# A change to a kernel

A Trainium2 kernel in raw Bass. Each change is traced through the code before it is run; then its result is given, and at the end why.

## The inputs

The reference program's inputs, by name, type and shape:

~~~text
x: float32 [4, 1024, 256]
cond_1024: float32 [4, 256]
ctx_1024: float32 [4, 77, 256]
L0_xcond_w_ada: float32 [256, 2304]
L0_xcond_b_ada: float32 [2304]
L0_xcond_w_qkv: float32 [256, 768]
L0_xcond_b_qkv: float32 [768]
L0_xcond_w_so: float32 [256, 256]
L0_xcond_b_so: float32 [256]
L0_xcond_w_q: float32 [256, 256]
L0_xcond_b_q: float32 [256]
L0_xcond_w_kv: float32 [256, 512]
L0_xcond_b_kv: float32 [512]
L0_xcond_w_co: float32 [256, 256]
L0_xcond_b_co: float32 [256]
L0_xcond_w_m1: float32 [256, 2048]
L0_xcond_b_m1: float32 [2048]
L0_xcond_w_m2: float32 [1024, 256]
L0_xcond_b_m2: float32 [256]
L1_xcond_ln_gamma: float32 [256]
L1_xcond_ln_beta: float32 [256]
L1_xcond_Wq: float32 [256, 256]
L1_xcond_Wk: float32 [256, 256]
L1_xcond_Wv: float32 [256, 256]
L1_xcond_router_W: float32 [768, 3]
L1_xcond_router_b: float32 [3]
L1_xcond_e_w1: float32 [3, 768, 512]
L1_xcond_e_b1: float32 [3, 512]
L1_xcond_e_w2: float32 [3, 512, 256]
L1_xcond_e_b2: float32 [3, 256]
L1_xcond_gate_w1: float32 [768, 256]
L1_xcond_gate_b1: float32 [256]
L1_xcond_gate_w2: float32 [256, 256]
L1_xcond_gate_b2: float32 [256]
L1_xcond_out_w: float32 [256, 256]
L1_xcond_out_b: float32 [256]
~~~

## The kernel

This version passes the check below. Parts that the changes do not touch are left out, as marked.

~~~python
from contextlib import ExitStack
import concourse.bass as bass
from concourse import mybir
F32 = mybir.dt.float32
BF16 = mybir.dt.bfloat16
ALU = mybir.AluOpType
ACT = mybir.ActivationFunctionType
AX = mybir.AxisListType
P = 128
NB, L, C = 4, 1024, 256
CB = C // P
WIN, SHIFT = 128, 64
TILES = 2
UT = TILES * WIN
UNITS = L // UT
H, D = 16, 16
SLOTS, PAIR, PAR = 4, 2, 2
# ... lines 18 to 22 left out
E = 3
RH = 2 * C
RB = RH // P
W1N = E * RH + C
W1B = W1N // P
EPS0, EPS1 = 1e-6, 1e-5
# ... lines 29 to 43 left out
       for bank, jobs in enumerate(BANK_JOBS) for i, name in enumerate(jobs)}
COLS = {}
# ... lines 46 to 54 left out
BIAS = ["so", "co", "mo", "e0", "e1", "e2", "g2"]
# ... lines 56 to 60 left out
def bass_pixart_experts(nc, x, cond, ctx_in, w_ada, b_ada, w_qkv, b_qkv, w_so, b_so, w_q, b_q, w_kv, b_kv,
# ... lines 62 to 66 left out
    with ExitStack() as stack:
# ... lines 68 to 85 left out
        MT = sb("MT", [P, CB, C])
# ... lines 87 to 91 left out
        mods = sb("mods", [P, NB, 12])
# ... lines 93 to 103 left out
        modS = sb("modS", [P, 4])
# ... lines 105 to 116 left out
        xin = sb("xin", [P, TILES, C])
        x1 = sb("x1", [P, TILES, C])
        x2 = sb("x2", [P, TILES, C])
        xnA = sb("xnA", [P, TILES, C])
        xnB = sb("xnB", [P, TILES, C])
# ... lines 122 to 134 left out
        S = prob_or_scores[:, :].rearrange("p (t h c) -> p t h c", t=TILES, h=H)
# ... lines 136 to 141 left out
        M1 = sb("M1", [P, TILES, H, 8])
# ... lines 143 to 147 left out
        hE = gT[:, :, :].rearrange("p (a k) t -> p a k t", a=2)
# ... lines 149 to 164 left out
        ew2 = gT
# ... lines 166 to 182 left out
        stats = [sem(f"ln_stats{i}") for i in range(4)]
        rstds = [sem(f"ln_rstd{i}") for i in range(4)]
        normed = [sem(f"normed{i}") for i in range(4)]
# ... lines 186 to 193 left out
        cols_loaded, ada_loaded, rows_loaded, wa_loaded = sem("cols_loaded"), sem("ada_loaded"), sem("rows_loaded"), sem("wa_loaded")
        folded_loaded, anchor_loaded, ew2_loaded, wb_loaded = sem("folded_loaded"), sem("anchor_loaded"), sem("ew2_loaded"), sem("wb_loaded")
        consts, dve_step, init_full, init_read, init_tanh = sem("consts"), sem("dve_step"), sem("init_full"), sem("init_read"), sem("init_tanh")
        silu_ready, helpers_ready, prepared, prepared_b = sem("silu_ready"), sem("helpers_ready"), sem("prepared"), sem("prepared_b")
        fold_full, fold_read = sem("fold_full"), sem("fold_read")
        fullA, readA, doneA, gatedA = sem("prepA_full"), sem("prepA_read"), sem("prepA_done"), sem("gatedA")
        fullB, readB, doneB, gatedB = sem("prepB_full"), sem("prepB_read"), sem("prepB_done"), sem("gatedB")
        mod_ready = sem("mod_ready")
        stepA, stepB = sem("prepA_step"), sem("prepB_step")
        passed = sem("passed")
        rrow = sb("rrow", [NB, E])
# ... lines 205 to 207 left out
        def wait_drained(eng, name, u):
            bank, i, n = JOB[name]
            eng.wait_ge(drained[bank], u * n + (i + 2))
# ... lines 211 to 213 left out
        def alone(eng):
            eng.sem_inc(passed, 1)
        def bank_of(name):
            return psum[JOB[name][0]]
        HEADS = [(s, j, e) for s in range(SLOTS) for j in range(PAIR) for e in range(PAR)]
        def head(s, i):
            return 8 * (i // PAR) + 2 * s + i % PAR
        col_loads = [("ada", b_ada, 9 * CB), ("qkv", b_qkv, 3 * CB), ("q", b_q, CB), ("kv", b_kv, 2 * CB), ("m1", b_m1, 2 * HJ),
                     ("gamma", gamma, CB), ("beta", beta, CB), ("e_b1", e_b1.rearrange("e r -> (e r)"), E * RB),
                     ("gate_b1", gate_b1, CB), ("cond", cond.rearrange("b c -> (b c)"), NB * CB),
                     ("e_b2", e_b2.rearrange("e c -> (e c)"), E * CB)]
# ... lines 225 to 228 left out
        ew1 = [e_w1[e].rearrange("(k p) n -> p k n", p=P) for e in range(E)]
        gw1 = blocks(gate_w1)
        def part_loads(dst, part):
            k = slice(part * CB, (part + 1) * CB)
            return [(dst[:, :, e * RH:(e + 1) * RH], ew1[e][:, k, :]) for e in range(E)] + \
                   [(dst[:, :, E * RH:W1N], gw1[:, k, :])]
        cols_loads = [(colrows[COLS[n]:COLS[n] + k, :], v.rearrange("(k p) -> k p", p=P)) for n, v, k in col_loads]
        ada_loads = [(Wada[k], w_ada[k * P:(k + 1) * P, :]) for k in range(CB)]
        def every_batch(dst, v):
            return dst, rank1(v).to_broadcast([NB, v.shape[0]])
        rows_loads = [every_batch(ada[:, :, :].rearrange("b s c -> b (s c)"), b_ada)] + \
                     [every_batch(rows[:, i, :], v) for i, v in enumerate((b_so, b_co, b_m2))]
        wa_loads = [(Wso[:, :, :], blocks(w_so)), (Wco[:, :, :], blocks(w_co)), (Wqkv[:, :, :], blocks(w_qkv)),
                    (Wkv[:, :, :], blocks(w_kv)), (Wq2[:, :, :], blocks(w_q))]
        folded_loads = [every_batch(rrow[:, :], router_b), (out_row[:, :], rank1(out_b)), (rows[0:1, BIAS.index("g2"), :], rank1(gate_b2)),
                        (Rw[:, :, :], blocks(router_w)), (outw, blocks(out_w)), (wk_sb, blocks(wk1)), (wq_sb, blocks(wq1))]
        anchor_loads = part_loads(W1an, 2)
# ... lines 246 to 253 stand in the diff
        def _(sp):
# ... lines 255 to 261 stand in the diff
                at = ((u >> 2) & 3) * L
                uu = u & 3
                first = at + uu * UT + SHIFT
                return first, first + WIN, at + ((uu + 1) & 3) * UT
            def load_x(u):
                r0, r1, r2 = spans(u)
                sp.dma_start(xin[:, 0, :], x_rows[bass.ds(r0, WIN), :]).then_inc(x_loaded, 16)
                sp.dma_start(xin[0:SHIFT, 1, :], x_rows[bass.ds(r1, SHIFT), :]).then_inc(x_loaded, 16)
                sp.dma_start(xin[SHIFT:WIN, 1, :], x_rows[bass.ds(r2, SHIFT), :]).then_inc(x_loaded, 16)
            def store_y(u):
                r0, r1, r2 = spans(u)
                sp.wait_ge(y_ready, u + 1)
                alone(sp)
                sp.dma_start(out_rows[bass.ds(r0, WIN), :], acc[:, 0, :]).then_inc(y_stored, 16)
                sp.dma_start(out_rows[bass.ds(r1, SHIFT), :], acc[0:SHIFT, 1, :]).then_inc(y_stored, 16)
                sp.dma_start(out_rows[bass.ds(r2, SHIFT), :], acc[SHIFT:WIN, 1, :]).then_inc(y_stored, 16)
            def load_wm2():
# ... lines 279 to 301 stand in the diff
                load_ctx(b + 1)
                with sp.Fori(0, UNITS - 1) as r:
                    u = b * UNITS + r
                    wait_drained(sp, "so", u + 1)
                    alone(sp)
# ... lines 307 to 309 left out
                wait_full(sp, "mo", u)
                alone(sp)
                load_wm2()
                wait_drained(sp, "so", u + 1)
                alone(sp)
                load_x(u + 2)
                store_y(u)
            sp.wait_ge(wm2_loaded, 16 * (NB + 1))
            sp.wait_ge(y_stored, 48 * NB * UNITS + 16)
            sp.wait_ge(x_loaded, 48 * (NB * UNITS + 2))
            sp.wait_ge(ctx_loaded, 16 * (NB + 1))
        @block.tensor
        def _(pe):
            def prep_weights():
                pe.wait_ge(consts, 9)
                pe.wait_ge(cols_loaded, 16 * len(cols_loads))
                pe.transpose(psum[0][:, 0:NCOL], colrows[:, :], ident[0:NCOL, 0:NCOL]).then_inc(init_full, 1)
                pe.wait_ge(silu_ready, 1)
                pe.wait_ge(ada_loaded, 16 * CB)
# ... lines 329 to 334 left out
                pe.wait_ge(wa_loaded, 16 * len(wa_loads))
# ... lines 336 to 347 left out
            def fold_bank(name):
                n = FOLD_JOBS.index(name)
                if n == 0:
                    pe.wait_ge(init_read, 9)
                if n >= 3:
                    pe.wait_ge(fold_read, n - 2)
                return psum[5 + n % 3]
            def fold_gates(b):
                bk = fold_bank(f"G{b}")
                for g in range(2):
                    m = pe.matmul(bk[:, g * C:(g + 1) * C], onehot[:, b, :], ada[:, 3 * g + 2, :], start=True, stop=True)
                m.then_inc(fold_full, 1)
            def fold_mlp_gates(n):
                bk = fold_bank(f"M{n}")
                for i in range(2):
# ... lines 363 to 369 stand in the diff
                m.then_inc(fold_full, 1)
                bk = fold_bank("r1")
                pe.wait_ge(fold_read, FOLD_JOBS.index("r0") + 1)
                for b in range(NB):
                    m = pe.matmul(bk[:, b * E:(b + 1) * E], onehot[:, b, :], rrow[:, :], start=True, stop=True)
                m.then_inc(fold_full, 1)
            def fold_expert_biases():
                for name, es in (("b01", (0, 1)), ("b2", (2,))):
                    bk = fold_bank(name)
                    for e in es:
                        for k in range(CB):
                            col = COLS["e_b2"] + e * CB + k
                            m = pe.matmul(bk[0:1, (e % 2) * C:(e % 2 + 1) * C], cols[:, col:col + 1], outw[:, k, :],
# ... lines 383 to 388 stand in the diff
                        for h in range(CB):
                            m = pe.transpose(bk[:, h * C + k * P:h * C + (k + 1) * P], w[:, k, h * P:(h + 1) * P], ident[:, :])
                    m.then_inc(fold_full, 1)
            def fold_qk():
                bk = fold_bank("MT")
                pe.wait_ge(fold_read, FOLD_JOBS.index("wq") + 1)
                for c in range(CB):
                    for h in range(CB):
                        m = pe.matmul(bk[:, c * C:(c + 1) * C], wkT[:, h, c * P:(c + 1) * P], wqT[:, h, :], start=(h == 0), stop=(h == CB - 1))
                m.then_inc(fold_full, 1)
            def fold_anchor():
                bk = fold_bank("anchor")
                pe.wait_ge(anchor_loaded, 16 * len(anchor_loads))
                for n in range(W1B):
                    for k in range(CB):
                        m = pe.matmul(bk[:, n * NB:(n + 1) * NB], W1an[:, k, n * P:(n + 1) * P], condT[:, k, :],
                                      start=(k == 0), stop=(k == CB - 1))
                m.then_inc(fold_full, 1)
            def fold_turn_second(e):
                pe.wait_ge(ew2_loaded, 16 if e < 2 else 32)
                src = e * RB if e < 2 else 0
                for h in range(CB):
                    bk = fold_bank(f"t{e}{h}")
                    for k in range(RB):
                        m = pe.transpose(bk[:, k * P:(k + 1) * P], ew2[:, src + k, h * P:(h + 1) * P], ident[:, :])
                    m.then_inc(fold_full, 1)
            def fold_second(e):
                pe.wait_ge(fold_read, FOLD_JOBS.index(f"t{e}1") + 1)
                for k2 in range(RB // 2):
                    bk = fold_bank(f"p{e}{k2}")
                    for k in (2 * k2, 2 * k2 + 1):
                        for h in range(CB):
                            m = pe.matmul(bk[:, (k % 2) * C:(k % 2 + 1) * C], e2T[h][:, k * P:(k + 1) * P], outw[:, h, :],
                                          start=(h == 0), stop=(h == CB - 1))
                    m.then_inc(fold_full, 1)
# ... lines 424 to 440 left out
            def prep_b_context(b):
# ... lines 442 to 445 left out
                for c in range(CB):
                    for k in range(CB):
                        m = pe.matmul(psum[3][:, C + c * LC:C + (c + 1) * LC], MT[:, k, c * P:(c + 1) * P], ctxT[:, k, :],
                                      start=(k == 0), stop=(k == CB - 1))
                m.then_inc(fullB, 1)
            def prep_b_evidence(b, n):
                if n == 0:
                    pe.wait_ge(readB, b * 5 + 1)
# ... lines 454 to 462 left out
            def turn(name, src, u, sem_, per):
                wait_free(pe, name, u)
                bk = bank_of(name)
                for t in range(TILES):
                    pe.wait_ge(sem_, u * per + (t + 1))
                    for f in range(CB):
                        m = pe.transpose(bk[:, f * UT + t * P:f * UT + (t + 1) * P], src[:, t, f * P:(f + 1) * P], ident[:, :])
                m.then_inc(full[JOB[name][0]], 1)
# ... lines 471 to 492 left out
            def a_k(u):
                wait_drained(pe, "ln1", u)
# ... lines 495 to 515 left out
            def a_turn_probs(t, s, u):
                pe.wait_ge(probs, u * (TILES * SLOTS) + (t * SLOTS + s + 1))
# ... lines 518 to 521 left out
            def a_values(t, s, u):
                if s == 0:
                    wait_free(pe, f"pv{t}", u)
                wait_drained(pe, f"p{t}{s}", u)
                for i in range(HPS):
                    h = head(s, i)
                    m = pe.matmul(psum[4][:, h * DV:(h + 1) * DV], probT[:, s, i, :], va[:, t, h, :], start=True, stop=True)
                if s == SLOTS - 1:
                    m.then_inc(full[4], 1)
# ... lines 531 to 548 left out
            def a_cross_scores(t, s, u):
                if t == 0 and s == 0:
                    wait_drained(pe, "q2", u)
                wait_free(pe, f"c{t}{s}", u)
                r = slice(32 * s, 32 * s + 32)
                for j in range(PAIR):
                    m = pe.matmul(psum[s][:, j * PAR * LC:(j + 1) * PAR * LC].rearrange("p (e k) -> p e k", e=PAR),
                                  q2T[r, j, t * P:(t + 1) * P], kc[r, :, j, :], start=True, stop=True)
                m.then_inc(full[s], 1)
            def a_turn_picked(t, s, u):
                if s % 2 == 0:
                    pe.wait_ge(picked, u * (TILES * 2) + (2 * t + s // 2 + 1))
                wait_free(pe, f"y{t}{s}", u)
                for i in range(HPS):
                    m = pe.transpose(psum[s][0:LC, i * P:(i + 1) * P], Dx[:, t, s * HPS + i, :], ident[:, :])
                m.then_inc(full[s], 1)
            def a_cross_values(t, s, u):
                if s == 0:
                    wait_free(pe, f"xv{t}", u)
                wait_drained(pe, f"y{t}{s}", u)
                for i in range(HPS):
                    h = head(s, i)
                    m = pe.matmul(psum[4][:, h * DV:(h + 1) * DV], probT[0:LC, s, i, :], vc[:, h, :], start=True, stop=True)
                if s == SLOTS - 1:
                    m.then_inc(full[4], 1)
            def b_hidden(j, u):
                name = f"m{j}"
                if j == 0:
                    wait_drained(pe, "ln3", u)
# ... lines 578 to 594 left out
            def b_turn_normed(u):
                turn("ln4", xnB, u, normed[3], TILES)
            def b_proto_scores(u):
                wait_drained(pe, "ln4", u)
                wait_free(pe, "ps", u)
                for t in range(TILES):
                    for k in range(CB):
                        m = pe.matmul(psum[7][:, t * (LC + E):(t + 1) * (LC + E)], nxT[:, k, t * P:(t + 1) * P], GpR[:, k, :],
# ... lines 603 to 610 left out
            def b_router(u):
                wait_free(pe, "rt", u)
                for t in range(TILES):
                    m = pe.matmul(psum[7][:, t * E:(t + 1) * E], wT[:, t * P:(t + 1) * P], Vp[:, W1N:W1N + E], start=True, stop=True)
# ... lines 615 to 631 left out
            def b_second(e, blocks_, u):
                name = f"e{e}"
                for k in blocks_:
# ... lines 635 to 639 left out
                    for t in range(TILES):
                        m = pe.matmul(psum[7][:, t * C:(t + 1) * C], hE[:, e % 2, k, t * P:(t + 1) * P], W2p[:, e * RB + k, :],
                                      start=False, stop=(k == RB - 1), skip_group_check=True)
                    if k == RB - 1:
# ... lines 644 to 649 left out
            def first_unit(u):
# ... lines 651 to 656 left out
                a_v(0, u)
                a_v(1, u)
                context_values(0)
# ... lines 660 to 708 stand in the diff
                pe.wait_ge(wb_loaded, 16 * (len(wb_loads) + len(evidence_loads)))
                pe.wait_ge(prepared_b, 1)
            def both(ua, ub, first=None, last=None):
                a_k(ua)
                if first is not None:
                    for name in ("hg", "h21", "g2"):
                        wait_drained(pe, name, ub - 1)
                    alone(pe)
                    prep_b_context(first)
                if last is not None:
                    context_turned(last)
                a_q(ua)
                if first is not None:
                    prep_b_evidence(first, 0)
                    prep_b_evidence(first, 1)
                a_v(0, ua)
                if last is not None:
                    context_keys(last)
                if first is not None:
                    prep_b_evidence(first, 2)
# ... lines 729 to 734 stand in the diff
                a_scores(0, 2, ua)
                if first is not None:
                    pe.wait_ge(readB, first * 5 + 5)
# ... lines 738 to 744 stand in the diff
                b_hidden(1, ub)
                a_turn_probs(0, 2, ua)
                a_turn_probs(0, 3, ua)
# ... lines 748 to 750 left out
                if first is not None:
                    pe.wait_ge(gatedB, first * HJ + HJ)
# ... lines 753 to 757 left out
                a_values(0, 0, ua)
                a_values(0, 1, ua)
                b_hidden(4, ub)
                a_values(0, 2, ua)
                a_values(0, 3, ua)
# ... lines 763 to 768 left out
                a_values(1, 0, ua)
                a_values(1, 1, ua)
                b_down(4, ub)
                a_values(1, 2, ua)
                a_values(1, 3, ua)
                b_hidden(5, ub)
                a_turn_outputs("o1", on, "pv1", ua)
                if last is not None:
# ... lines 777 to 785 left out
                for s in range(SLOTS):
                    a_cross_scores(0, s, ua)
                a_cross_scores(1, 0, ua)
                a_cross_scores(1, 1, ua)
                b_turn_normed(ub)
                a_cross_scores(1, 2, ua)
                a_cross_scores(1, 3, ua)
                b_proto_scores(ub)
                b_first_nx("h00", 0, ub)
# ... lines 795 to 797 left out
                b_first_evidence("h00", 0, ub)
# ... lines 799 to 804 left out
                for s in range(SLOTS):
                    a_turn_picked(0, s, ua)
                b_first("h20", 2 * RH, ub)
                a_cross_values(0, 0, ua)
                a_cross_values(0, 1, ua)
# ... lines 810 to 836 left out
        def _(act):
            def copy_job(dst, name, u, view=None):
                wait_full(act, name, u)
                act.activation(dst, bank_of(name)[:, :] if view is None else view, ACT.Copy).then_inc(drained[JOB[name][0]], 1)
# ... lines 841 to 852 left out
            def a_modulate(name, mod, u):
                if name == "ln1":
                    act.wait_ge(mod_ready, u + 1)
# ... lines 856 to 867 left out
            def a_exp(t, s, u):
                wait_drained(act, f"s{t}{s}", u)
                act.activation(prob[:, s], prob[:, s], ACT.Exp, scale=float(D) ** -0.5).then_inc(probs, 1)
# ... lines 871 to 881 left out
            def a_cross_exp(t, half, u):
                act.wait_ge(shifted, u * (TILES * SLOTS) + (2 * (2 * t + half) + 2))
# ... lines 884 to 893 left out
            def b_tanh_first(name, dst, d0, n0, u):
                i = FIRST_ORDER.index(name)
# ... lines 896 to 901 left out
                for n in range(2):
                    o = dst[:, d0 + n, :]
# ... lines 904 to 908 left out
            def b_modulate(u):
                modulate(hB, "ln3", u, lambda f: modB[:, f:f + 1], lambda f: modB[:, CB + f:CB + f + 1])
# ... lines 911 to 925 left out
            def stage_a(u):
                a_modulate("ln1", modS, u)
                a_keys(u)
                a_copy_values(u)
                for s in range(SLOTS):
                    a_exp(0, s, u)
                for s in range(SLOTS):
                    a_copy_turned(0, s, u, "p")
                for s in range(SLOTS):
                    a_exp(1, s, u)
                for s in range(SLOTS):
# ... lines 937 to 940 left out
                for t in range(TILES):
                    for s in range(SLOTS):
                        a_copy_scores(t, s, u)
                for t in range(TILES):
                    a_cross_exp(t, 0, u)
                    a_cross_exp(t, 1, u)
                    for s in range(SLOTS):
                        a_copy_turned(t, s, u, "y", LC)
                a_copy_outputs("o2", oT2, u)
# ... lines 950 to 959 stand in the diff
                b_tanh_mlp(0, ub)
                a_exp(0, 3, ua)
                a_copy_values(ua)
# ... lines 963 to 967 left out
                for s in range(SLOTS):
                    a_exp(1, s, ua)
# ... lines 970 to 979 left out
                if last is not None:
# ... lines 981 to 983 left out
                for s in range(SLOTS):
# ... lines 985 to 992 left out
                b_tanh_first("h00", hE[:, 0], 0, 0, ub)
                b_route_exp(ub)
                b_tanh_first("h01", hE[:, 0], 2, 2, ub)
                a_cross_exp(0, 0, ua)
                b_tanh_first("h10", hE[:, 1], 0, 4, ub)
                a_cross_exp(0, 1, ua)
                b_tanh_first("h11", hE[:, 1], 2, 6, ub)
                for s in range(SLOTS):
                    a_copy_turned(0, s, ua, "y", LC)
                b_tanh_first("h20", hE[:, 0], 0, 8, ub)
                a_cross_exp(1, 0, ua)
                a_cross_exp(1, 1, ua)
                b_tanh_first("h21", hE[:, 0], 2, 10, ub)
                for s in range(SLOTS):
# ... lines 1007 to 1016 left out
            with act.Fori(0, NB) as b:
                both(b * UNITS + 1, b * UNITS, first=b)
# ... lines 1019 to 1023 left out
        def _(pool):
            def rstd_of(i, eps, u):
                pool.wait_ge(stats[i], u * 4 + 4)
                alone(pool)
                pool.tensor_scalar(vare[i][:, :], mv[i][:, :, 1], eps, None, ALU.add).then_inc(rstds[i], 1)
                pool.wait_ge(rstds[i], u * 2 + 1)
                pool.tensor_tensor(rstd[i][:, :], vare[i][:, :], neghalf[:, :], ALU.pow).then_inc(rstds[i], 1)
            def a_shift(t, s, u):
                pool.wait_ge(topk, u * TOPK_PER_UNIT + (topk_base(t, s) + HPS))
                g = slice(s * HPS, (s + 1) * HPS)
                pool.tensor_tensor(Dx[:, t, g, :], S[:, t, g, :], M1[:, t, g, 0:1].to_broadcast([P, HPS, LC]), ALU.subtract)\
                    .then_inc(shifted, 1)
            def gate_a(b):
                for n, (dst, w) in enumerate(((Wso_g, Wso), (Wco_g, Wco))):
                    for k in range(CB):
                        pool.tensor_tensor(dst[:, k, :], w[:, k, :], Gall[:, bass.ds((b & 3) * 3 + n, 1), :]
# ... lines 1040 to 1045 left out
            def cross(u):
                for t in range(TILES):
                    for s in range(SLOTS):
                        a_shift(t, s, u)
# ... lines 1050 to 1056 stand in the diff
                rstd_of(2, EPS0, ub)
                if first is not None:
                    gate_b(first)
                if last is not None:
                    wait_full(pool, "co", ub)
                    alone(pool)
                    gate_a(last)
                rstd_of(1, EPS0, ua)
                rstd_of(3, EPS1, ub)
# ... lines 1066 to 1071 left out
            pool.memset(va[:, :, :, :], 1.0).then_inc(consts, 1)
            pool.memset(vc[:, :, :], 1.0).then_inc(consts, 1)
            pool.memset(bias3[:, :, :], 0.0).then_inc(consts, 1)
            pool.wait_ge(consts, 8)
# ... lines 1076 to 1081 stand in the diff
            pool.wait_ge(prepared_b, 1)
            with pool.Fori(0, NB) as b:
                both(b * UNITS + 1, b * UNITS, first=b)
                with pool.Fori(1, UNITS - 1) as r:
# ... lines 1086 to 1089 left out
        def _(dve):
# ... lines 1091 to 1100 left out
            def three_parts(np_, r0, r1):
                n = r1 - r0
                cur = rows[0:np_, r0:r1, :]
                part, rest = split_b[0:np_, 0:n, :], split[0:np_, 0:n, :]
                for p in range(3):
                    chain(dve.tensor_copy(part, cur))
                    chain(dve.tensor_copy(bias3[32 * p:32 * p + np_, r0:r1, :], part))
                    if p < 2:
                        chain(dve.tensor_tensor(rest, cur, part, ALU.subtract))
                        cur = rest
            def prep_weights():
# ... lines 1112 to 1125 left out
                dve.tensor_scalar(siluT[:, :, :], siluT[:, :, :], 0.5, None, ALU.mult).then_inc(silu_ready, 1)
                for n, col in enumerate((COLS["qkv"] + 2 * CB, COLS["kv"] + CB)):
                    chain(dve.tensor_copy(bv4[:, n], cols[:, col:col + CB].rearrange("p (k a) -> p k a", a=1).to_broadcast([P, CB, NB])))
                chain(dve.tensor_scalar(b1half[:, :], cols[:, COLS["m1"]:COLS["m1"] + HJ], 0.5, None, ALU.mult))
# ... lines 1130 to 1135 stand in the diff
                    v = ada[:, s0:s1, :].rearrange("b s c -> b (s c)")
                    read_job(1 + n, lambda: dve.tensor_tensor(v, psum[1 + n][0:NB, 0:(s1 - s0) * C], v, ALU.add))
                so_co = rows[:, 0:2, :].rearrange("b n c -> b (n c)")
                read_job(6, lambda: dve.tensor_tensor(so_co, psum[6][0:NB, :], so_co, ALU.add))
                def read_mods():
                    v = psum[7][:, 0:12 * NB].rearrange("p (n b) -> p b n", b=NB)
                    for n, one in enumerate((1.0, 0.0, 1.0, 0.0, 1.0, 0.0)):
                        i = dve.tensor_scalar(mods[:, :, n * CB:(n + 1) * CB], v[:, :, n * CB:(n + 1) * CB], one, None, ALU.add)
# ... lines 1144 to 1150 left out
            def prep_bias_rows():
                three_parts(NB, 0, 3)
                dve.tensor_copy(M2[0:1, 2, 0:1], rows[0:1, 0, 0:1]).then_inc(prepared, 1)
            def read_fold(name, *ops):
                n = FOLD_JOBS.index(name)
# ... lines 1156 to 1158 left out
                ops[-1](psum[5 + n % 3]).then_inc(fold_read, 1)
            def fold_gates(b):
                read_fold(f"G{b}", lambda bk: dve.tensor_copy(Gall[:, b * 3:b * 3 + 2, :].rearrange("p g c -> p (g c)"), bk[:, :]))
            def fold_mlp_gates(n):
                read_fold(f"M{n}", *[lambda bk, i=i: dve.tensor_scalar(Gall[:, (2 * n + i) * 3 + 2, :], bk[:, i * C:(i + 1) * C], 0.5, None, ALU.mult)
                                     for i in range(2)])
            def fold_router():
                dve.wait_ge(folded_loaded, 16 * len(folded_loads))
                dve.tensor_copy(GpR[:, :, LC:LC + E], Rw[:, 0:CB, :])
                read_fold("r0", lambda bk: dve.tensor_tensor(rrow[:, :], bk[0:NB, 0:E], rrow[:, :], ALU.add))
                read_fold("r1", lambda bk: dve.tensor_copy(rbias_all[:, :, :].rearrange("p b e -> p (b e)"), bk[:, 0:NB * E]))
            def fold_expert_biases():
                dve.wait_ge(folded_loaded, 16 * len(folded_loads))
                e0 = BIAS.index("e0")
                read_fold("b01", *[lambda bk, e=e: dve.tensor_tensor(rows[0:1, e0 + e, :], bk[0:1, e * C:(e + 1) * C], out_row[:, :], ALU.add)
                                   for e in range(2)])
                read_fold("b2", lambda bk: dve.tensor_tensor(rows[0:1, e0 + 2, :], bk[0:1, 0:C], out_row[:, :], ALU.add))
                dve.wait_ge(fold_read, FOLD_JOBS.index("b2") + 1)
                chain(dve.tensor_scalar(rows[0:1, e0:e0 + E, :], rows[0:1, e0:e0 + E, :], 0.5, None, ALU.mult))
            def fold_turn_qk():
                for name, w in (("wk", wkT), ("wq", wqT)):
                    read_fold(name, lambda bk: dve.tensor_copy(w[:, :, :].rearrange("p h c -> p (h c)"), bk[:, :]))
            def fold_qk():
                read_fold("MT", lambda bk: dve.tensor_copy(MT[:, :, :].rearrange("p h c -> p (h c)"), bk[:, :]))
            def fold_anchor():
                def read(bk):
                    v = bk[:, 0:W1B * NB].rearrange("p (n b) -> p b n", b=NB)
                    b1 = cols[:, COLS["e_b1"]:COLS["e_b1"] + W1B]
                    for b in range(NB):
                        i = dve.tensor_tensor(betas[:, b, :], v[:, b, :], b1, ALU.add)
                    return i
                read_fold("anchor", read)
            def fold_turn_second(e):
                for h in range(CB):
                    read_fold(f"t{e}{h}", lambda bk: dve.tensor_copy(e2T[h], bk[:, :]))
            def fold_second(e):
                for k2 in range(RB // 2):
                    k = e * RB + 2 * k2
                    read_fold(f"p{e}{k2}", lambda bk: dve.tensor_scalar(W2p[:, k:k + 2, :].rearrange("p k c -> p (k c)"), bk[:, :], 0.25, None, ALU.mult))
            def prepared_for_b():
                dve.wait_ge(wb_loaded, 16 * (len(wb_loads) + len(evidence_loads)))
                dve.tensor_scalar(Wg2[:, :, :], Wg2[:, :, :], 0.5, None, ALU.mult).then_inc(prepared_b, 1)
            def prep_a(b):
                bb = b & 3
                dve.tensor_copy(modC[:, :], mods[:, bass.ds(bb, 1), 4:8].rearrange("p a n -> p (a n)")).then_inc(stepA, 1)
# ... lines 1204 to 1221 left out
            def prep_b(b):
                dve.tensor_copy(modB[:, :], mods[:, bass.ds(b, 1), 8:12].rearrange("p a n -> p (a n)")).then_inc(stepB, 1)
# ... lines 1224 to 1229 left out
            def prep_b_context(b):
# ... lines 1231 to 1233 left out
                dve.tensor_copy(GpR[:, :, 0:LC], psum[3][:, C:C + CB * LC].rearrange("p (k c) -> p k c", k=CB)).then_inc(readB, 1)
            def prep_b_evidence(b, k):
# ... lines 1236 to 1238 left out
                dve.tensor_copy(Vp[:, c0:c1], psum[(7, 6, 5, 3)[k]][0:LC, 0:c1 - c0]).then_inc(readB, 1)
            def ln_stats(i, src, u):
                for t in range(TILES):
                    dve.bn_stats(stat[i][:, t, :], src[:, t, :]).then_inc(stats[i], 1)
                dve.wait_ge(stats[i], u * 4 + 2)
                alone(dve)
                for t in range(TILES):
                    dve.bn_aggr(mv[i][:, t, :], stat[i][:, t, :]).then_inc(stats[i], 1)
            def ln_apply(i, src, dst, u):
                dve.wait_ge(rstds[i], u * 2 + 2)
                dve.wait_ge(stats[i], u * 4 + 4)
                for t in range(TILES):
                    dve.tensor_scalar(dst[:, t, :], src[:, t, :], mv[i][:, t, 0:1], rstd[i][:, t:t + 1], ALU.subtract, ALU.mult)\
                       .then_inc(normed[i], 1)
# ... lines 1253 to 1263 left out
            def a_subtract(t, s, u):
                dve.wait_ge(row_max, u * (TILES * SLOTS) + (t * SLOTS + s + 1))
# ... lines 1266 to 1285 left out
            def a_topk(t, s, u, steps=(0, 1, 2, 3)):
                if 0 in steps:
                    wait_drained(dve, f"c{t}{s}", u)
                base = u * TOPK_PER_UNIT + topk_base(t, s)
                if 0 in steps:
                    alone(dve)
                def phase(n, one):
                    if n not in steps:
                        return
                    for i in range(HPS):
                        if n and i % 2 == 0:
                            dve.wait_ge(topk, base + ((n - 1) * HPS + i + 2))
                            alone(dve)
                        one(s * HPS + i).then_inc(topk, 1)
                phase(0, lambda h: dve.max(M1[:, t, h, :], S[:, t, h, :]))
                phase(1, lambda h: dve.match_replace(K[:, h, :], M1[:, t, h, :], S[:, t, h, :], KNOCKED))
                phase(2, lambda h: dve.max(M2[:, h, :], K[:, h, :]))
                phase(3, lambda h: dve.match_replace(K[:, h, :], M2[:, h, :], K[:, h, :], KNOCKED))
# ... lines 1304 to 1309 left out
            def b_swiglu(j, u):
                name = f"m{j}"
                w = tb_of(name)
                dve.wait_ge(tanh_done, u * len(TANH_ORDER) + (TANH_ORDER.index(name) + 1))
# ... lines 1314 to 1318 left out
            def b_silu(name, dst, d0, u):
                wait_drained(dve, name, u)
                o = dst[:, d0:d0 + 2, :].rearrange("p k t -> p (k t)")
                dve.scalar_tensor_tensor(o, tb[tb_of(name)][:, :], 1.0, o, ALU.add, ALU.mult).then_inc(gated, 1)
            def b_proto_shift(u):
                wait_full(dve, "ps", u)
                both = psum[7][:, 0:TILES * (LC + E)].rearrange("p (t c) -> p t c", t=TILES)
                v = both[:, :, 0:LC]
                dve.tensor_reduce(pm[:, :], v, AX.X, ALU.max).then_inc(proto_max, 1)
                dve.tensor_tensor(rn[:, :, :], both[:, :, LC:LC + E], rbias[:, :].rearrange("p (a e) -> p a e", a=1).to_broadcast([P, TILES, E]), ALU.add)\
# ... lines 1329 to 1340 left out
            def b_route_shift(u):
                wait_full(dve, "rt", u)
                v = psum[7][:, 0:TILES * E].rearrange("p (t c) -> p t c", t=TILES)
# ... lines 1344 to 1349 left out
                dve.tensor_tensor(rl[:, :, :], rl[:, :, :], rm[:, :].rearrange("p (t a) -> p t a", a=1).to_broadcast([P, TILES, E]),
                                  ALU.subtract).then_inc(route_steps, 1)
            def b_route_norm(u):
# ... lines 1353 to 1357 left out
                dve.tensor_tensor(rp[:, :, :], rl[:, :, :], rs[:, :].rearrange("p (t a) -> p t a", a=1).to_broadcast([P, TILES, E]),
# ... lines 1359 to 1378 left out
                dve.tensor_tensor(flat(acc), flat(x2), flat(acc), ALU.add).then_inc(y_ready, 1)
            def a_load(u):
                dve.wait_ge(x_loaded, u * 48 + 48)
# ... lines 1382 to 1429 stand in the diff
                ln_apply(0, xin, xnA, u + 1)
                a_topk(1, 3, u)
# ... lines 1432 to 1441 stand in the diff
                wait_drained(dve, "co", u)
            def both(ua, ub, first=None, last=None):
                ln_stats(2, x2, ub)
                if first is not None:
                    prep_b_context(first)
                if last is not None:
                    context_turned(last)
                a_bias_queries(ua)
                ln_apply(2, x2, xnB, ub)
                if first is not None:
                    prep_b(first)
                if last is not None:
                    prep_a(last)
                if first is not None:
                    prep_b_evidence(first, 0)
                    prep_b_evidence(first, 1)
                if last is not None:
                    context_keys(last)
                if first is not None:
                    prep_b_evidence(first, 2)
                    prep_b_evidence(first, 3)
                if last is not None:
                    context_values(last)
                a_softmax(0, range(SLOTS), ua)
# ... lines 1466 to 1475 left out
                a_residual(x1, xin, "so", ua)
                wait_drained(dve, "so", ua)
                ln_stats(1, x1, ua)
                b_swiglu(6, ub)
                ln_apply(1, x1, xnA, ua)
# ... lines 1481 to 1483 left out
                ln_stats(3, x2, ub)
                a_topk(0, 0, ua, (0, 1))
                ln_apply(3, x2, xnB, ub)
                a_topk(0, 0, ua, (2, 3))
                a_topk(0, 1, ua, (0, 1))
                b_proto_shift(ub)
                a_topk(0, 1, ua, (2, 3))
                b_proto_norm(ub)
# ... lines 1492 to 1499 stand in the diff
                a_topk(1, 0, ua)
                a_pick(0, 1, ua)
                a_topk(1, 1, ua)
                b_silu("h10", hE[:, 1], 0, ub)
                b_mix(0, ub)
                a_norm_input(ua + 1)
                b_silu("h11", hE[:, 1], 2, ub)
                a_topk(1, 2, ua)
                wait_full(dve, "ln2", ua)
                ln_apply(0, xin, xnA, ua + 1)
                a_topk(1, 3, ua)
                b_silu("h20", hE[:, 0], 0, ub)
# ... lines 1512 to 1515 left out
                b_silu("h21", hE[:, 0], 2, ub)
                b_silu("hg", gs, 0, ub)
# ... lines 1518 to 1523 left out
                alone(dve)
            prep_weights()
            first_unit(0)
            with dve.Fori(0, NB) as b:
                both(b * UNITS + 1, b * UNITS, first=b)
# ... lines 1529 to 1553 left out
~~~

## The check

Each version is built for the chip and then run in the instruction-level simulator with its race detector on. The run must end, and the outputs must be finite and agree with the reference within bounds. A version can fail by a data race, a semaphore race, a deadlock, NaN or inf, wrong values, a read of memory that it has not written, or a refusal by the build. The simulator fills memory that was never written with NaN and refuses most reads of bytes that still belong to an earlier tile. The race detector takes semaphore waits and drains, with what follows from them, as order. Queue order serves between TensorE's matmuls and transposes, except in the row-tile case below; on another engine it does not order a compute instruction's write after an earlier compute instruction's read, whatever the distance. It also counts as data races, when nothing orders them, two engines on one PSUM bank and 32-partition quadrant, reads included; two matmuls from different row tiles of one tiling mode into one bank and quadrant; and two Pool instructions in which different Q7 cores both read or both write the same 16 partitions, the cores being counted from each operand's start partition. A wait on an engine's compute instruction covers its earlier compute instructions. Most reads of SBUF or PSUM bytes last written under another tensor's name are refused, padding included.

## Change 1, to the kernel above

~~~diff
--- before.py
+++ after.py
@@ -246,8 +246,8 @@
         wb_loads = [(Wm1[:, :, :], blocks(w_m1)), (Wg2[:, :, :], blocks(gate_w2)), (Wv1[:, :, :], blocks(wv1))] + part_loads(W1nx, 0)
         evidence_loads = part_loads(W1ev, 1)
         e2_rows = e_w2.rearrange("e (k p) n -> p (e k) n", p=P)
-        FOLD_JOBS = ["G1", "G2", "G3", "M0", "M1", "r0", "r1", "b01", "b2", "wk", "wq", "MT", "anchor"] + \
-                    [f"{x}{e}{i}" for e in range(E) for x in "tp" for i in range(CB)]
+        FOLD_JOBS = ["wk", "wq", "MT"] + [f"{x}{e}{i}" for e in range(E) for x in "tp" for i in range(CB)] + \
+                    ["b01", "b2", "G1", "G2", "G3", "r0", "r1", "M0", "M1", "anchor"]
         assert RB // 2 == CB
         block = stack.enter_context(nc.Block())
         @block.sync
@@ -255,7 +255,7 @@
             for s in (*drained, mixed):
                 sp.sem_inc(s, 1)
             sp.sem_inc(y_stored, 16)
-            for loads, loaded in ((cols_loads, cols_loaded), (ada_loads, ada_loaded), (rows_loads, rows_loaded), (wa_loads, wa_loaded)):
+            for loads, loaded in ((cols_loads, cols_loaded), (ada_loads, ada_loaded)):
                 for dst, src in loads:
                     sp.dma_start(dst, src).then_inc(loaded, 16)
             def spans(u):
@@ -279,23 +279,26 @@
                 sp.dma_start(Wm2_g[:, :, :], blocks(w_m2)).then_inc(wm2_loaded, 16)
             def load_ctx(b):
                 sp.dma_start(ctx_sb[:, :], ctx_rows[bass.ds((b & 3) * LC, LC), :]).then_inc(ctx_loaded, 16)
-            load_ctx(0)
             load_x(0)
-            for loads, loaded in ((folded_loads, folded_loaded), (anchor_loads, anchor_loaded)):
+            for loads, loaded in ((rows_loads, rows_loaded), (wa_loads, wa_loaded)):
                 for dst, src in loads:
                     sp.dma_start(dst, src).then_inc(loaded, 16)
+            load_ctx(0)
+            for dst, src in folded_loads:
+                sp.dma_start(dst, src).then_inc(folded_loaded, 16)
             sp.dma_start(ew2[:, :, :], e2_rows[:, 0:2 * RB, :]).then_inc(ew2_loaded, 16)
-            for dst, src in wb_loads:
-                sp.dma_start(dst, src).then_inc(wb_loaded, 16)
+            for loads, loaded in ((anchor_loads, anchor_loaded), (wb_loads, wb_loaded)):
+                for dst, src in loads:
+                    sp.dma_start(dst, src).then_inc(loaded, 16)
+            sp.wait_ge(fold_read, FOLD_JOBS.index("t01") + 1)
+            sp.dma_start(ew2[:, 0:RB, :], e2_rows[:, 2 * RB:3 * RB, :]).then_inc(ew2_loaded, 16)
             wait_drained(sp, "so", 0)
             load_x(1)
+            sp.wait_ge(fold_read, FOLD_JOBS.index("b2") + 1)
+            load_wm2()
             sp.wait_ge(fold_read, FOLD_JOBS.index("anchor") + 1)
             for dst, src in evidence_loads:
                 sp.dma_start(dst, src).then_inc(wb_loaded, 16)
-            sp.wait_ge(fold_read, FOLD_JOBS.index("t01") + 1)
-            sp.dma_start(ew2[:, 0:RB, :], e2_rows[:, 2 * RB:3 * RB, :]).then_inc(ew2_loaded, 16)
-            sp.wait_ge(fold_read, len(FOLD_JOBS))
-            load_wm2()
             with sp.Fori(0, NB) as b:
                 sp.wait_ge(fullA, b * 3 + 1)
                 alone(sp)
@@ -363,7 +366,6 @@
                     m = pe.matmul(bk[:, i * C:(i + 1) * C], onehot[:, 2 * n + i, :], ada[:, 8, :], start=True, stop=True)
                 m.then_inc(fold_full, 1)
             def fold_router():
-                pe.wait_ge(folded_loaded, 16 * len(folded_loads))
                 bk = fold_bank("r0")
                 for k in range(CB):
                     m = pe.matmul(bk[0:NB, 0:E], condT[:, k, :], Rw[:, 2 * CB + k, :], start=(k == 0), stop=(k == CB - 1))
@@ -383,6 +385,7 @@
                                           start=(k == 0), stop=(k == CB - 1))
                     m.then_inc(fold_full, 1)
             def fold_turn_qk():
+                pe.wait_ge(folded_loaded, 16 * len(folded_loads))
                 for name, w in (("wk", wk_sb), ("wq", wq_sb)):
                     bk = fold_bank(name)
                     for k in range(CB):
@@ -660,49 +663,50 @@
                 pe.wait_ge(readA, 3)
                 for s in range(SLOTS):
                     a_scores(0, s, u)
-                fold_gates(1)
+                fold_turn_qk()
                 for s in range(SLOTS):
                     a_turn_probs(0, s, u)
-                fold_gates(2)
+                fold_qk()
                 for s in range(SLOTS):
                     a_scores(1, s, u)
-                fold_gates(3)
-                for s in range(SLOTS):
-                    a_values(0, s, u)
-                fold_mlp_gates(0)
+                fold_turn_second(0)
+                a_values(0, 0, u)
+                a_values(0, 1, u)
+                fold_second(0)
+                a_values(0, 2, u)
+                a_values(0, 3, u)
+                fold_turn_second(1)
                 for s in range(SLOTS):
                     a_turn_probs(1, s, u)
-                fold_mlp_gates(1)
-                for s in range(SLOTS):
-                    a_values(1, s, u)
-                fold_router()
+                fold_second(1)
+                a_values(1, 0, u)
+                a_values(1, 1, u)
+                fold_turn_second(2)
+                a_values(1, 2, u)
+                a_values(1, 3, u)
+                fold_second(2)
                 a_turn_outputs("o1", on, "pv1", u)
                 fold_expert_biases()
                 pe.wait_ge(prepared, 1)
                 pe.wait_ge(gatedA, 4)
                 a_project("o1", oT, "so", Wso_g, u)
-                fold_turn_qk()
-                fold_qk()
+                for b in range(1, NB):
+                    fold_gates(b)
                 a_turn_query(u)
+                fold_router()
                 a_query(u)
+                for n in range(2):
+                    fold_mlp_gates(n)
+                for s in range(SLOTS):
+                    a_cross_scores(0, s, u)
+                for s in range(SLOTS):
+                    a_cross_scores(1, s, u)
+                fold_anchor()
                 for t in range(TILES):
                     for s in range(SLOTS):
-                        a_cross_scores(t, s, u)
-                fold_anchor()
-                fold_turn_second(0)
-                for s in range(SLOTS):
-                    a_turn_picked(0, s, u)
-                fold_second(0)
-                for s in range(SLOTS):
-                    a_cross_values(0, s, u)
-                fold_turn_second(1)
-                fold_second(1)
-                fold_turn_second(2)
-                for s in range(SLOTS):
-                    a_turn_picked(1, s, u)
-                fold_second(2)
-                for s in range(SLOTS):
-                    a_cross_values(1, s, u)
+                        a_turn_picked(t, s, u)
+                    for s in range(SLOTS):
+                        a_cross_values(t, s, u)
                 a_turn_input(u + 1)
                 a_turn_outputs("o2", on2, "xv1", u)
                 a_project("o2", oT2, "co", Wco_g, u)
@@ -729,6 +733,7 @@
                     prep_b_evidence(first, 3)
                 a_scores(0, 0, ua)
                 a_scores(0, 1, ua)
+                turn("ln3", xnB, ub, normed[2], TILES)
                 if last is not None:
                     context_values(last)
                 a_v(1, ua)
@@ -738,7 +743,6 @@
                 if last is not None:
                     pe.wait_ge(readA, last * 3 + 3)
                 a_scores(0, 3, ua)
-                turn("ln3", xnB, ub, normed[2], TILES)
                 a_turn_probs(0, 0, ua)
                 b_hidden(0, ub)
                 a_turn_probs(0, 1, ua)
@@ -950,10 +954,10 @@
             def both(ua, ub, first=None, last=None):
                 a_modulate("ln1", modS, ua)
                 a_keys(ua)
-                a_exp(0, 0, ua)
                 if first is not None:
                     act.wait_ge(doneB, first + 1)
                 b_modulate(ub)
+                a_exp(0, 0, ua)
                 a_exp(0, 1, ua)
                 a_copy_turned(0, 0, ua, "p")
                 a_exp(0, 2, ua)
@@ -1050,7 +1054,6 @@
                         if (t, s) == (1, 1):
                             rstd_of(0, EPS0, u + 1)
             def stage_a(u):
-                rstd_of(0, EPS0, u)
                 rstd_of(1, EPS0, u)
                 cross(u)
             def both(ua, ub, first=None, last=None):
@@ -1076,6 +1079,7 @@
             pool.affine_select(out=ident[:, :], in_=ident[:, :], compare_op=ALU.not_equal, fill=1.0, base=0,
                                pattern=[[-1, P]], channel_multiplier=1).then_inc(consts, 1)
             pool.wait_ge(consts, 9)
+            rstd_of(0, EPS0, 0)
             pool.wait_ge(init_read, 9)
             gate_a(0)
             stage_a(0)
@@ -1130,6 +1134,9 @@
                 for e, m in enumerate((maskE, maskO)):
                     chain(dve.tensor_scalar(kbias[:, e, :], cols[:, COLS["qkv"] + CB:COLS["qkv"] + 2 * CB], m[:, 0:1], None, ALU.mult))
                 dve.tensor_copy(condT[:, :, :], cond_cols).then_inc(helpers_ready, 1)
+                a_load(0)
+                ln_stats(0, xin, 0)
+                ln_apply(0, xin, xnA, 0)
                 dve.wait_ge(rows_loaded, 16 * len(rows_loads))
                 for n in range(5):
                     s0, s1 = 2 * n, min(2 * n + 2, 9)
@@ -1382,48 +1389,48 @@
             def a_norm_input(u):
                 a_load(u)
                 ln_stats(0, xin, u)
-                if not isinstance(u, int) or u > 0:
-                    wait_drained(dve, "ln1", u - 1)
-                    alone(dve)
+                wait_drained(dve, "ln1", u - 1)
+                alone(dve)
                 dve.tensor_copy(modS[:, :], mods[:, bass.ds((u >> 2) & 3, 1), 0:4].rearrange("p a n -> p (a n)")).then_inc(mod_ready, 1)
             def first_unit(u):
-                a_norm_input(u)
-                ln_apply(0, xin, xnA, u)
+                dve.tensor_copy(modS[:, :], mods[:, 0, 0:4]).then_inc(mod_ready, 1)
+                prep_bias_rows()
                 context_turned(0)
                 a_bias_queries(u)
                 context_keys(0)
                 context_values(0)
                 a_softmax(0, range(SLOTS), u)
-                fold_gates(1)
-                fold_gates(2)
+                fold_turn_qk()
+                fold_qk()
                 a_softmax(1, range(SLOTS), u)
-                fold_gates(3)
+                fold_turn_second(0)
+                fold_second(0)
                 a_normalise(0, "pv0", on, 0, u)
-                fold_mlp_gates(0)
-                fold_mlp_gates(1)
-                prep_bias_rows()
+                fold_turn_second(1)
+                fold_second(1)
+                fold_turn_second(2)
                 a_normalise(1, "pv1", on, 1, u)
                 wait_drained(dve, "pv1", u)
                 for count in (full[4], drained[4]):
                     dve.sem_inc(count, 1)
-                fold_router()
+                fold_second(2)
                 fold_expert_biases()
                 a_residual(x1, xin, "so", u)
                 wait_drained(dve, "so", u)
                 ln_stats(1, x1, u)
-                fold_turn_qk()
+                for b in range(1, NB):
+                    fold_gates(b)
                 ln_apply(1, x1, xnA, u)
-                fold_qk()
-                three_parts(1, BIAS.index("e0"), len(BIAS))
+                fold_router()
+                for n in range(2):
+                    fold_mlp_gates(n)
                 for s in range(SLOTS):
                     a_topk(0, s, u)
                 a_pick(0, 0, u)
                 a_topk(1, 0, u)
                 a_pick(0, 1, u)
+                a_topk(1, 1, u)
                 fold_anchor()
-                fold_turn_second(0)
-                a_topk(1, 1, u)
-                fold_second(0)
                 a_norm_input(u + 1)
                 a_topk(1, 2, u)
                 wait_full(dve, "ln2", u)
@@ -1432,10 +1439,7 @@
                 a_pick(1, 0, u)
                 a_pick(1, 1, u)
                 a_normalise(2, "xv0", on2, 0, u)
-                fold_turn_second(1)
-                fold_second(1)
-                fold_turn_second(2)
-                fold_second(2)
+                three_parts(1, BIAS.index("e0"), len(BIAS))
                 a_normalise(3, "xv1", on2, 1, u)
                 prepared_for_b()
                 a_residual(x2, x1, "co", u)
@@ -1492,8 +1496,8 @@
                 a_topk(0, 2, ua)
                 b_route_shift(ub)
                 a_topk(0, 3, ua, (0, 1))
+                b_silu("h00", hE[:, 0], 0, ub)
                 b_route_norm(ub)
-                b_silu("h00", hE[:, 0], 0, ub)
                 a_topk(0, 3, ua, (2, 3))
                 b_silu("h01", hE[:, 0], 2, ub)
                 a_pick(0, 0, ua)
~~~

### Trace

**Step 1, the hunks in order.**
- `FOLD_JOBS` is reordered, which changes every fold's wait value and most folds' bank `psum[5 + n % 3]`.
- SP: `load_x(0)` moves before rows/wa, `load_ctx(0)` after them. The second `ew2` load now precedes `load_x(1)`, and `load_wm2` waits for `b2` instead of all jobs.
- PE: the `folded_loaded` wait moves from `fold_router` to `fold_turn_qk`. The `first_unit` folds are reordered.
- PE `both`: `turn("ln3", ...)` moves from after `a_scores(0, 3)` to after `a_scores(0, 1)`.
- ACT `both`: `a_exp(0, 0)` moves after `b_modulate`.
- Pool: `rstd_of(0, EPS0, 0)` moves out of `stage_a`, ahead of the `init_read` wait.
- DVE: unit 0's load, stats and apply go into `prep_weights`. `modS` and `prep_bias_rows` open `first_unit`, folds follow the new order, and the second `three_parts` moves late.
- DVE `both`: `b_silu("h00")` moves before `b_route_norm`.

**Step 2, do the fold indices agree?** The list gives wk 0, wq 1, MT 2, t00 3, t01 4, p00 5, p01 6, t10 7, t11 8, p10 9, p11 10, t20 11, t21 12, p20 13, p21 14, b01 15, b2 16, G1 to G3 17 to 19, r0 20, r1 21, M0 22, M1 23, anchor 24. PE calls qk turn, MT, t0, p0, t1, p1, t2, p2, biases, gates, router, mlp gates, anchor. DVE calls them in the same sequence. Both queues match the list.

**Step 3, can the folds block each other?**
- First: wk waits only `init_read` 9.
- Middle: t10 (n=7) waits `fold_read` 5. DVE read t01 before `a_normalise(0, ...)`, and that needs `a_values(0, 3)`, which PE issues before t10. p10 waits 9, which DVE supplies after that normalise.
- t20 waits `ew2_loaded` 32. SP issues that load after `fold_read` 5 and before `wait_drained(sp, "so", 0)`, so there is no cycle.
- p20 waits 13 (t21 read), placed before DVE's `a_normalise(1, ...)`. That normalise needs `a_values(1, 3)`, issued before p20.
- Last: anchor waits 22 (r1 read), and DVE reads r1 and M0/M1 before any topk. No circular wait appears.

**Step 4, are the fold operands loaded and safe to overwrite?** `folded_loaded` is now awaited in `fold_turn_qk`, and later PE uses of `Rw` and `outw` follow it in queue. Writing `ew2[:, 0:RB, :]` after `fold_read` 5 follows both e=0 transposes. The overwrite of `e2T` by t20 waits for t20's full count, which covers p11's reads. The aliases behind `e2T`, `wkT`, `split`, `outw` and `Wm2_g` are left out and stay open.

**Step 5, the early layer norm.** DVE waits `x_loaded` 48, reaches `stats[0]` 4, then waits `rstds[0]` 2. Pool runs `rstd_of(0, EPS0, 0)` after `consts` 9 and before its `init_read` wait, so it does not depend on DVE's later jobs. SP issues `load_x(0)` with no wait ahead of it. This completes. Unit 1 goes through `cross`, and the counts are unchanged.

**Step 6, the `modS` and `rows` reads.** `ln_stats` and its wait used to stand between the write of `mods` and the copy to `modS`. That wait is gone, and `prep_bias_rows` now reads `rows` soon after job 6. Whether `prep_weights` ends with a wait covering jobs 6 and 7 is in left-out lines, so the point is a risk and not a finding.

**Step 7, `ln3` in `both` with `first`.** At ub = 0, PE issues evidence 0 to 3 into banks `(7, 6, 5, 3)[k]`. DVE reads each with `dve.tensor_copy(Vp[:, c0:c1], psum[(7, 6, 5, 3)[k]]...)`, raising `readB`. PE's covering wait is `pe.wait_ge(readB, first * 5 + 5)`, which stands after `a_scores(0, 2, ua)`. The old `turn("ln3")` followed it; the new one precedes it. Is the bank of ln3 one of 7, 6, 5?

**Step 8, deducing that bank.**
- During the first unit the folds own banks 5 to 7 with no tie to `drained`, so A's jobs there sit in 0 to 4. Cross scores use `psum[s]` and pv uses `psum[4]`.
- ACT's `a_copy_values` follows all four `a_exp(0, s)`, while the v matmuls precede `a_scores(0, 3)` on PE. If v lay in a scores bank it would need draining before those scores, which would be a cycle. So v lies in bank 4.
- Could ln3 be in bank 4? The old order put it after `a_v(1, ua)`, with `b_modulate` ahead of `a_copy_values` on ACT. ln3 would wait for v to drain while ACT waited for ln3 to fill, so bank 4 is excluded.
- Could it be in 0 to 3? It would then lie between a scores job and a turned-probs job of that bank, and unit 0 would have to make up its missing count. Only `full[4], drained[4]` get such increments.
- What remains is 5, 6 or 7, and all three hold evidence.

**Step 9, does another wait order the DVE read before the transposes?** `turn` has `wait_free`, which counts `drained`; the evidence reads raise `readB` instead. Its other wait is on `normed[2]`. DVE's `ln_apply(2, x2, xnB, ub)` comes before `prep_b_evidence(first, 0)`, so that count can be reached while every evidence read is still ahead. The queries that scores need come from `a_bias_queries(ua)`, also before the evidence. `readB` 1, awaited before evidence 0, covers only the context read. For b = 0 `readB` may be 1 while ln3 needs at least 2, 3 or 4 according to its bank; b = 3 has 16 against 17 to 19. Part of PE's `prep_b_evidence` is left out, but evidence 3 targets bank 3 and nothing printed there waits for the last three reads. The Trainium skill's PSUM page requires engines to be kept apart by bank and quadrant. Here PE writes a bank that VectorE may be reading, and may also destroy unread evidence. This does not close.

**Step 10, the remaining places.** On ACT, `b_modulate` before `a_exp(0, 0)` needs ln3 full. PE reaches that without needing any exp, so there is no deadlock. In the middle iterations (`first` None) no evidence exists and the early turn is harmless. `b_silu("h00")` waits for tanh h00, which ACT issues before `b_route_exp`, so the swap closes. The late `three_parts` precedes `prepared_for_b`, whose `prepared_b` signal follows chained writes.

**Step 11, weighing.** The fold reordering and SP order hold up on the printed lines. The strongest fault is `turn("ln3")` passing ahead of the `readB` wait and overwriting an evidence bank in 5 to 7. The possible unordered `mods` or `rows` read comes earlier in time and would be the same kind of fault, but hidden lines decide it. Wrong values could follow, yet the detector should report first. The forecast is a data race, with doubt left only for waits in the omitted lines.

Verdict before the run: it fails with a data race (chance of passing: 17 in 100).

### Result

The version failed with a data race.

~~~text
PsumBankConflict: PSUM bank conflict (core 0): DVE READ(bank5) and the earlier PE WRITE(bank5) both use PSUM bank 5, partitions 0-31, and nothing orders them: the earlier instruction is PE instruction #388 and engine DVE is only synchronized with PE instructions through #377.
Prior Instruction I-913 :  PE Matmult wait:S[normed2]>=R[PE_tmp_910] out=[dt.float32@bank5_set+128:[[512, 128], [1, 128]]] in=[dt.float32@ident_set:[[128, 128], [1, 128]], dt.float32@xnB_set+256:[[512, 128], [1, 128]]] start_tensor_calc=True stop_tensor_calc=True is_transpose=True tile_size=(128, 128) tile_position=(0, 0) 
Current Instruction I-4739 : DVE TensorCopy out=[dt.float32@Vp_set+1024:[[1795, 77], [1, 512]]] in=[dt.float32@bank5_set:[[512, 77], [1, 512]]]  update:S[prepB_read]++1
~~~

## Trying a fix

Steps 7 to 9 found this fault. PE instruction #388 is the moved `turn("ln3")` transpose writing bank 5; DVE's `prepB_read` copy from bank 5, synchronized with PE only through #377, reads evidence 2. The `readB` wait must precede the early turn; moving it keeps that turn.

~~~diff
--- before.py
+++ after.py
@@ -734,4 +734,6 @@
                 a_scores(0, 0, ua)
                 a_scores(0, 1, ua)
+                if first is not None:
+                    pe.wait_ge(readB, first * 5 + 5)
                 turn("ln3", xnB, ub, normed[2], TILES)
                 if last is not None:
@@ -739,6 +741,4 @@
                 a_v(1, ua)
                 a_scores(0, 2, ua)
-                if first is not None:
-                    pe.wait_ge(readB, first * 5 + 5)
                 if last is not None:
                     pe.wait_ge(readA, last * 3 + 3)
~~~

Count `first * 5 + 5` covers the context read and all four evidence reads, so bank 5 is free before `ln3`, and bank 3 stays guarded before `a_scores(0, 3)`. DVE reads the evidence before `a_softmax`, so the earlier wait should close no cycle. Remaining risks are left-out waits, a context job of the `last` call sharing bank 5, and faults in the reordered folds or late rows that the first stop hid. Chance of passing: 77 in 100.

The patched version passed the check.

The run confirms that waiting for `readB` before the turn removes the conflict; it was in the simulator, not on a chip. The patch cures the fault. With `first` set, `ln3`, `a_v(1, ua)` and `a_scores(0, 2, ua)` now follow all the evidence reads. Bank 5 alone would need `first * 5 + 4`; the fifth read is that of bank 3, which `a_scores(0, 3, ua)` needs. Where `first` is None, the early turn is untouched. The try's doubt about a context job in bank 5 rested on left-out lines. The printed code shows no other place to mend.

## Why change 1 failed

The deciding rule is in the check and on the Trainium skill's PSUM page: accesses by two engines to one bank and quadrant need an order between them. Before the change the turn stood after `a_scores(0, 3, ua)`, behind the `readB` wait. A chip could be harmed: the page describes a collision error and wrong read data, and the transpose can overwrite evidence before `Vp` takes it (not run).

The trace in hindsight. The forecast was right, by the real cause. Step 9 decided it: `normed[2]` can be met with `readB` at 1, and the printed `readB` wait comes too late. One detail is false and harmless: Step 3 says that wk waits only for `init_read` 9, but `fold_turn_qk` first waits for `folded_loaded`, as Step 4 notes; SP issues those loads with no wait ahead of them, so no cycle arises. Recounted: fold indices 0 to 24, `readB` 4 for bank 5 at b = 0, 19 at b = 3.

Step 8 inferred the bank from order, because the job table is left out; the message settles it as bank 5. Step 9 also relied on no wait hiding in `prep_b_evidence`, which the message bears out.

Step 6's doubt about `mods` and `rows` rested on left-out lines. The patched version keeps those accesses and passes, so the checker accepts them. Step 4's open aliases pass there too. That pass does not settle the chip.

To carry over. When a PE write into a PSUM bank moves earlier past a semaphore wait, list the banks and quadrants whose reads that wait covered, and check that another wait, or what follows from one, still orders the last read before the write. A data-ready wait such as `normed[2]` does not by itself free the destination bank; it does so only if the reads come before the signal that it counts.
